# A change to a kernel

A Trainium2 kernel in raw Bass. Each change is traced through the code before it is run; then its result is given, and at the end why.

## The inputs

From the reference program:

~~~python
kernel_name = 'mk_lm_tower_d1_tok_ids256_r4_a9478b'
~~~

The reference program's inputs, by name, type and shape:

~~~text
x: int32 [128, 128]
L0_tok_emb_table: float32 [25001, 64]
L0_tok_geo_table: float32 [25001, 64]
L0_tok_visit_table: float32 [25001, 24]
L0_tok_w_item: float32 [64, 64]
L0_tok_b_item: float32 [64]
L0_tok_w_geo: float32 [64, 64]
L0_tok_b_geo: float32 [64]
L0_tok_w_visit: float32 [24, 64]
L0_tok_b_visit: float32 [64]
L0_tok_w_fuse: float32 [192, 64]
L0_tok_b_fuse: float32 [64]
L0_tok_ln_gamma: float32 [64]
L0_tok_ln_beta: float32 [64]
L0_attn_Wq: float32 [64, 64]
L0_attn_bq: float32 [64]
L0_attn_Wk: float32 [64, 64]
L0_attn_bk: float32 [64]
L0_attn_Wv: float32 [64, 64]
L0_attn_bv: float32 [64]
L0_attn_Wo: float32 [64, 64]
L0_attn_bo: float32 [64]
L0_ffn_attention_mask: float32 [8, 1, 1, 1024]
L0_ffn_wr: float32 [64, 1]
L0_ffn_br: float32 [1]
L0_ffn_w1: float32 [64, 256]
L0_ffn_b1: float32 [256]
L0_ffn_w2: float32 [256, 64]
L0_ffn_b2: float32 [64]
~~~

## The kernel

This version passes the check below. Parts that the changes do not touch are left out, as marked.

~~~python
from contextlib import ExitStack
import concourse.bass as bass
from concourse import mybir
F32 = mybir.dt.float32
F32R = mybir.dt.float32r
BF16 = mybir.dt.bfloat16
I32 = mybir.dt.int32
ALU = mybir.AluOpType
ACT = mybir.ActivationFunctionType
AX = mybir.AxisListType.X
P = 128
D = 64
VD = 24
FEAT = 2 * D + VD
HEADS = 4
HD = D // HEADS
HID = 4 * D
GB = 4
NG = P // GB
GT = GB * P
KEEP = P // 2 - 1
LN_EPS = 1e-5
SCALE = HD ** -0.5
LOWEST = -3.0e38
FIRST = 4
OC = 16
_COLS = [
# ... lines 28 to 37 left out
PACKED = _at
SPLIT = COL["w_1"][1]
def build(nc, ids, table, packed, out):
    with ExitStack() as ctx:
        def sb(name, shape, dt=F32):
            return ctx.enter_context(nc.sbuf_tensor(name, shape, dt))
        def sem(name):
            return ctx.enter_context(nc.semaphore(name))
# ... lines 46 to 49 left out
        hi = {n: w_hi[:, COL[n][0]:COL[n][1]] for n in ("w_q", "w_k", "w_v", "w_1")}
        lo = {n: w_lo[:, COL[n][0]:COL[n][1]] for n in ("w_q", "w_k", "w_v", "w_1")}
        wo_part = sb("wo_part", [P, 3, D], BF16)
        wo_rest = sb("wo_rest", [P, 2, D])
        ident = w["ident"]
        ident_bf = sb("ident_bf", [P, P], BF16)
        ones_r = sb("ones_r", [P, P], F32R)
# ... lines 57 to 62 left out
        R = sb("R", [P, P, D])
        Y = sb("Y", [P, P, D])
        W = sb("W", [P, P])
        idx = [sb(f"idx{p}", [P, GB], I32) for p in range(2)]
        G = [sb(f"G{p}", [P, GB, FEAT]) for p in range(2)]
# ... lines 68 to 89 left out
        V = [sb(f"V{p}", [P, GB, HEADS, HD + 1]) for p in range(2)]
# ... lines 91 to 96 left out
        o_t = sb("o_t", [P, GT], BF16)
        x3 = sb("x3", [P, GB, D])
        x3s = sb("x3s", [P, GB, 2, D], F32R)
        x3t = sb("x3t", [P, GT], F32R)
        xw = sb("xw", [P, GB, D])
        hid = sb("hid", [P, 2, GT])
        wt_rank = sb("wt_rank", [P, P])
        left = sb("left", [P, P])
        top = sb("top", [P, 8])
        over = sb("over", [P, P])
        equal = sb("equal", [P, P])
        order = sb("order", [P, P])
        room = sb("room", [P, 1])
        coef_t = sb("coef_t", [P, P])
        coef = sb("coef", [P, P])
        bank = [ctx.enter_context(nc.psum_tensor(f"bank{n}", [P, 512], F32)) for n in range(8)]
# ... lines 113 to 119 left out
        S = {n: sem(n) for n in (
# ... lines 121 to 132 left out
        wT_ready, topk_step, coefT_ready, cT_ready, coef_ready = (
            sem(n) for n in ("wT_ready", "topk_step", "coefT_ready", "cT_ready", "coef_ready"))
        scaled, summed, pool_scaled, pool_summed = (
            sem(n) for n in ("scaled", "summed", "pool_scaled", "pool_summed"))
        stored = sem("stored")
        passed = sem("passed")
        def wait(eng, name, per, g, k=None, alone=False):
            k = per if k is None else k
            if type(g) is int:
                if g < 0:
                    return
                if g >= NG:
                    g, k = NG - 1, per
            eng.wait_ge(S[name], g * per + k)
            if alone and type(g) is not int:
                eng.sem_inc(passed, 1)
        def on(g):
            return type(g) is not int or 0 <= g < NG
        def of(tile, g):
            return tile[:, bass.ds(g * GB, GB)]
        def pipeline(eng, step, ahead=2):
            turns = (NG - ahead - FIRST) // 2
            for i in range(-2, FIRST):
                step(i, i % 2, i // 2)
            with eng.Fori(0, turns) as t:
                for odd in range(2):
                    step(t * 2 + (FIRST + odd), odd, t + FIRST // 2)
            for i in range(FIRST + 2 * turns, NG + 2):
                step(i, i % 2, i // 2)
        block = ctx.enter_context(nc.Block())
        @block.sync
        def _(sp):
            sp.dma_start(ids_sb[:, :], ids).then_inc(ids_in, 16)
            sp.dma_start(wt[:, :], packed).then_inc(consts_in, 16)
            sp.wait_ge(zeros_ready, 4)
            sp.wait_ge(bd_zeros_ready, 1)
            def step(i, odd, half):
                b, c = i + 1, i
                if on(c):
                    wait(sp, "max_t_ready", 1, c)
                    wait(sp, "st_ready", GB, c - 1)
                    sp.dma_start(max_row[0:1, :, :].rearrange("p b (h q) -> p (b h) q", h=HEADS
                                                              ).bitcast(F32),
                                 max_t[:, :].bitcast(F32)).then_inc(S["max_row_in"], 16)
                if on(b):
                    wait(sp, "kh_ready", 1, b)
                    wait(sp, "s_ready", GB, b - 1)
                    for h in range(HEADS):
                        rows = slice(32 * h, 32 * h + 32)
                        sp.dma_start(k_bd[rows, :, h, :].bitcast(F32),
                                     k_hi[1 - odd][rows, :].rearrange("p (b k) -> p b k", b=GB
                                                                      ).bitcast(F32)
                                     ).then_inc(S["k_bd_in"], 16)
                    wait(sp, "qs_ready", 1, b)
                    wait(sp, "st_ready", GB, b - 2)
                    for h in range(HEADS):
                        rows = slice(32 * h, 32 * h + 32)
                        sp.dma_start(q_bd[1 - odd][rows, :, h, :].bitcast(F32),
                                     q_s[rows, :].rearrange("p (b q) -> p b q", b=GB).bitcast(F32)
                                     ).then_inc(S["q_bd_in"], 16)
            pipeline(sp, step)
            for n in range(P // OC):
                if n % 4 == 3:
                    sp.wait_ge(pool_summed, n // 4 + 1)
                else:
                    sp.wait_ge(summed, n - n // 4 + 1)
                part = slice(n * OC, (n + 1) * OC)
                sp.dma_start(out[part, :, :].rearrange("b t d -> t b d"), R[:, part, :]
                             ).then_inc(stored, 16)
            sp.wait_ge(stored, 16 * (P // OC))
        @block.gpsimd
        def _(pool):
            def fetch(g, par):
                pool.tensor_copy(idx[par][:, :], of(idx_all, g)).then_inc(S["idx_ready"], 1)
                wait(pool, "idx_ready", 1, g, alone=True)
                wait(pool, "gt_ready", 1, g - 2, alone=True)
                wait(pool, "gv_ready", 1, g - 2, alone=True)
                wait(pool, "u_ready", 1, g - 2, alone=True)
                for b in range(GB):
                    pool.indirect_dma_start(
                        G[par][:, b, :], None, table,
                        bass.IndirectOffsetOnAxis(ap=idx[par][:, b:b + 1], axis=0),
                    ).then_inc(gathered[par], 16)
            def rstd(mv, rs, src, dst, g):
                wait(pool, src, 1, g, alone=True)
                pool.tensor_scalar(rs[:, :], mv[:, :, 1], LN_EPS, None, ALU.add
                                   ).then_inc(S[dst], 1)
                wait(pool, dst, 2, g, 1, alone=True)
                pool.tensor_tensor(rs[:, :], rs[:, :], minus_half[:, :], ALU.pow
                                   ).then_inc(S[dst], 1)
            def visit(g, par, g_half):
                pool.wait_ge(gathered[par], g_half * 64 + 64)
                wait(pool, "vt_ready", 1, g - 1, alone=True)
                pool.tensor_copy(gv[:, :, :], G[par][:, :, 2 * D:FEAT]).then_inc(S["gv_ready"], 1)
# ... lines 227 to 239 left out
            def step(i, odd, half):
                a, d, nxt = i + 2, i - 2, i + 3
                if on(d):
                    rstd(mv3, rs3, "mv3_ready", "rs3_ready", d)
                if on(nxt):
                    fetch(nxt, 1 - odd)
                if on(d):
                    wait(pool, "x3_ready", 1, d, alone=True)
                    wait(pool, "w_ready", 1, d - 1, alone=True)
                    pool.tensor_tensor(xw[:, :, :], x3[:, :, :],
                                       w["wr"].unsqueeze(1).to_broadcast([P, GB, D]), ALU.mult
                                       ).then_inc(S["xw_ready"], 1)
                    pool.tensor_tensor(of(R, d), of(R, d), x3[:, :, :], ALU.add
                                       ).then_inc(S["r_ready"], 1)
                if on(a):
                    wait(pool, "h1_ready", 1, a - 1, alone=True)
                    pool.tensor_tensor(
                        u0[:, :, :], of(valid, a).unsqueeze(2).to_broadcast([P, GB, D]),
                        b_tenth[:, :].unsqueeze(1).to_broadcast([P, GB, D]), ALU.mult
                    ).then_inc(S["u0_ready"], 1)
                    wait(pool, "u0_ready", 1, a, alone=True)
                    pool.tensor_tensor(u[:, :, :], u0[:, :, :], G[odd][:, :, 0:D], ALU.add
                                       ).then_inc(S["u_ready"], 1)
                if on(nxt):
                    visit(nxt, 1 - odd, half + 1 + odd)
                if on(a):
                    rstd(mv1, rs1, "mv1_ready", "rs1_ready", a)
                    wait(pool, "rs1_ready", 2, a, alone=True)
                    pool.tensor_tensor(rs1[:, :], rs1[:, :], of(valid, a), ALU.mult
                                       ).then_inc(S["rm1_ready"], 1)
                if on(a):
                    rstd(mv2, rs2, "mv2_ready", "rs2_ready", a)
            pipeline(pool, step, ahead=3)
            pool.wait_ge(coef_ready, 1)
            wait(pool, "y_ready", 1, NG - 1, alone=True)
            wait(pool, "r_ready", 1, NG - 1, alone=True)
            for m, n in enumerate(range(3, P // OC, 4)):
                part = slice(n * OC, (n + 1) * OC)
                pool.tensor_tensor(Y[:, part, :], Y[:, part, :],
                                   coef[:, part].unsqueeze(2).to_broadcast([P, OC, D]), ALU.mult
                                   ).then_inc(pool_scaled, 1)
                pool.wait_ge(pool_scaled, m + 1)
                pool.tensor_tensor(R[:, part, :], R[:, part, :], Y[:, part, :], ALU.add
                                   ).then_inc(pool_summed, 1)
        @block.scalar
        def _(act):
            act.wait_ge(consts_ready, 1)
            act.wait_ge(zeros_ready, 3)
            def step(i, odd, half):
                a, b, c, e, d = i + 2, i + 1, i, i - 1, i - 2
                if on(a):
                    wait(act, "gt_ready", 1, a)
                    act.activation(ig_in[:, :], bank[4][:, :], ACT.Copy).then_inc(S["gt_out"], 1)
                    wait(act, "vt_ready", 1, a)
                    act.activation(vi_in[0:GB * VD, :], bank[5][0:GB * VD, 0:P], ACT.Copy
                                   ).then_inc(S["vt_out"], 1)
                    wait(act, "ig_ready", 1, a)
                    act.activation(cat[:, :], bank[6][:, :], ACT.Gelu, bias=w["b_ig"]
                                   ).then_inc(S["cat_ready"], 1)
                    wait(act, "vi_ready", 1, a)
                    act.activation(catv[:, :], bank[7][:, 0:2 * P], ACT.Gelu, bias=w["b_vi"]
                                   ).then_inc(S["catv_ready"], 1)
                if on(a):
                    wait(act, "fu_ready", 1, a)
                    wait(act, "ft_ready", 1, a - 1)
                    act.activation(fused[:, :], bank[6][:, 0:2 * P], ACT.Gelu, bias=w["b_fu"]
                                   ).then_inc(S["fused_ready"], 1)
                if on(c):
                    wait(act, "mt_ready", 1, c)
                    wait(act, "max_row_in", 16, c - 1)
                    act.activation(max_t[:, :], bank[0][0:GB * HEADS, 0:P], ACT.Copy
                                   ).then_inc(S["max_t_ready"], 1)
                if on(b):
                    wait(act, "xt_ready", 1, b)
                    wait(act, "v_ready", 1, b - 1)
                    act.activation(x2t[:, :], bank[4][:, :], ACT.Copy).then_inc(S["x2t_ready"], 1)
                if on(d):
                    wait(act, "x3t_ready", 1, d)
                    act.activation(x3t[:, :], bank[7][:, :], ACT.Copy).then_inc(S["x3t_out"], 1)
                if on(b):
                    wait(act, "q_ready", 1, b)
                    wait(act, "qs_ready", 1, b - 1)
                    act.activation(q_mask[:, :].bitcast(F32R), bank[4][:, :], ACT.Identity,
                                   bias=bq_lo[:, :], scale=w["lo_row"]).then_inc(S["qm_ready"], 1)
                    wait(act, "k_ready", 1, b)
                    wait(act, "st_ready", GB, b - 2)
                    wait(act, "k_bd_in", 64, b - 2)
                    act.activation(k_hi[1 - odd][:, :], bank[3][:, :], ACT.Identity,
                                   bias=w["b_k"]).then_inc(S["kh_ready"], 1)
                if on(d):
                    wait(act, "f2_ready", 1, d - 1)
                    for m in range(2):
                        wait(act, "f1_ready", 2, d, m + 1)
                        act.activation(hid[:, m, :], bank[7 - m][:, :], ACT.Gelu_apprx_tanh,
                                       bias=w["b_1"][:, m:m + 1]).then_inc(S["hid_ready"], 1)
                for s in range(GB):
                    if on(c):
                        wait(act, "pv_ready", 1, c - 1)
                        wait(act, "st_ready", GB, c, s + 1)
                        act.activation(prob[:, s, :, :].rearrange("p h q -> p (h q)"),
                                       bank[s][:, :], ACT.Exp, scale=SCALE
                                       ).then_inc(S["prob_ready"], 1)
                    if s == 1 and on(e):
                        wait(act, "ot_ready", 1, e)
                        wait(act, "wo_ready", 1, e - 1)
                        act.activation(o_t[:, :], bank[5][:, 0:GT // 2].bitcast(BF16), ACT.Copy
                                       ).then_inc(S["o_t_ready"], 1)
            pipeline(act, step)
        @block.vector
        def _(dve):
# ... lines 350 to 379 left out
            def stats(src, st, mv, st_done, mv_done, g):
                for b in range(GB):
                    last = dve.bn_stats(st[:, b, :], src(b))
                last.then_inc(S[st_done], 1)
                wait(dve, st_done, 1, g, alone=True)
                for b in range(GB):
                    last = dve.bn_aggr(mv[:, b, :], st[:, b, :])
                last.then_inc(S[mv_done], 1)
            def normalize(dst, src, mv, rs, done, g):
                for b in range(GB):
                    last = dve.tensor_scalar(dst[:, b, :], src(b), mv[:, b, 0:1], rs[:, b:b + 1],
                                             ALU.subtract, ALU.mult)
                last.then_inc(S[done], 1)
            def split(dst, src, hi_done, lo_done, g):
                dve.tensor_copy(dst[:, :, 0, :], src[:, :, :]).then_inc(S[hi_done], 1)
                wait(dve, hi_done, 1, g)
                dve.tensor_tensor(dst[:, :, 1, :], src[:, :, :], dst[:, :, 0, :].bitcast(F32),
                                  ALU.subtract).then_inc(S[lo_done], 1)
            def kept(g):
                return lambda s: R[:, bass.ds(g * GB + s, 1), :].rearrange("p b d -> p (b d)")
            ft = bank[5][:, 0:GB * D].rearrange("p (b d) -> p b d", b=GB)
            n = [setup_steps]
            def done(ins):
                n[0] += 1
                ins.then_inc(topk_step, 1)
                dve.wait_ge(topk_step, n[0])
            def select():
                dve.wait_ge(wT_ready, 1)
                done(dve.tensor_scalar(wt_rank[:, :], bank[0][:, 0:P], w["br"], None, ALU.add))
                done(dve.tensor_copy(left[:, :], wt_rank[:, :]))
                for _ in range(KEEP // 8):
                    done(dve.max(top[:, :], left[:, :]))
                    done(dve.match_replace(left[:, :], top[:, :], left[:, :], LOWEST))
                done(dve.max(top[:, :], left[:, :]))
                least = top[:, KEEP % 8 - 1:KEEP % 8]
                done(dve.tensor_scalar(over[:, :], wt_rank[:, :], least, None, ALU.is_gt))
                done(dve.tensor_scalar(equal[:, :], wt_rank[:, :], least, None, ALU.is_equal))
                done(dve.tensor_tensor_scan(order[:, :], ones_r[:, :].bitcast(F32), equal[:, :], 0.0,
                                            ALU.mult, ALU.add))
                done(dve.tensor_reduce(room[:, :], over[:, :], AX, ALU.add, negate=True))
                done(dve.tensor_scalar(room[:, :], room[:, :], float(KEEP), None, ALU.add))
                done(dve.scalar_tensor_tensor(order[:, :], order[:, :], room[:, :], equal[:, :],
                                              ALU.is_le, ALU.mult))
                done(dve.tensor_tensor(order[:, :], order[:, :], over[:, :], ALU.add))
                dve.tensor_tensor(coef_t[:, :], order[:, :], wt_rank[:, :], ALU.mult
                                  ).then_inc(coefT_ready, 1)
            def step(i, odd, half):
                a, b, c, e, d = i + 2, i + 1, i, i - 1, i - 2
                if on(d):
                    wait(dve, "wo_ready", 1, d)
                    dve.tensor_tensor(of(R, d), of(R, d),
                                      bank[6][:, 0:GB * D].rearrange("p (b d) -> p b d", b=GB),
                                      ALU.add).then_inc(S["h2_ready"], 1)
                    wait(dve, "h2_ready", 1, d, alone=True)
                    stats(kept(d), st3, mv3, "st3_ready", "mv3_ready", d)
                if on(c):
                    for s in range(GB):
                        wait(dve, "s_ready", GB, c, s + 1)
                        dve.tensor_reduce(neg_max[:, HEADS * s:HEADS * s + HEADS],
                                          bank[s][:, :].rearrange("p (h k) -> p h k", h=HEADS),
                                          AX, ALU.max, negate=True).then_inc(S["max_ready"], 1)
                if on(b):
                    wait(dve, "rs2_ready", 2, b)
# ... lines 443 to 446 left out
                if on(d):
                    wait(dve, "rs3_ready", 2, d)
                    wait(dve, "r_ready", 1, d - 1)
                    normalize(x3, kept(d), mv3, rs3, "x3_ready", d)
                    wait(dve, "x3_ready", 1, d)
# ... lines 452 to 495 left out
                if on(a):
# ... lines 497 to 502 left out
                    last.then_inc(S["h1_ready"], 1)
                    wait(dve, "h1_ready", 1, a, alone=True)
                    stats(kept(a), st2, mv2, "st2_ready", "mv2_ready", a)
                if type(d) is int and d == NG - 1:
                    select()
                if on(d):
                    wait(dve, "f2_ready", 1, d)
                    dve.tensor_tensor(
                        of(Y, d), bank[7][:, 0:GB * D].rearrange("p (b d) -> p b d", b=GB),
                        w["b2"].unsqueeze(1).to_broadcast([P, GB, D]), ALU.add
                    ).then_inc(S["y_ready"], 1)
            pipeline(dve, step)
            dve.wait_ge(cT_ready, 1)
            dve.tensor_copy(coef[:, :], bank[1][:, 0:P]).then_inc(coef_ready, 1)
            dve.wait_ge(coef_ready, 1)
            wait(dve, "r_ready", 1, NG - 1)
            m = 0
            for k in range(P // OC):
                if k % 4 == 3:
                    continue
                part = slice(k * OC, (k + 1) * OC)
                dve.tensor_tensor(Y[:, part, :], Y[:, part, :],
                                  coef[:, part].unsqueeze(2).to_broadcast([P, OC, D]), ALU.mult
                                  ).then_inc(scaled, 1)
                m += 1
                dve.wait_ge(scaled, m)
                dve.tensor_tensor(R[:, part, :], R[:, part, :], Y[:, part, :], ALU.add
                                  ).then_inc(summed, 1)
        @block.tensor
        def _(pe):
# ... lines 533 to 535 left out
            def values(e, odd, seqs):
                for s in seqs:
                    for h in range(HEADS):
                        at = (s * HEADS + h) * (HD + 1)
                        last = mm(bank[5][:, at:at + HD + 1], prob[:, s, h, :],
                                  V[1 - odd][:, s, h, :], start=True, stop=True)
                return last
            def scores_t(c, odd, seqs):
                for s in seqs:
                    tok = slice(s * P, (s + 1) * P)
                    q = q_bd[odd][:, s, :, :].rearrange("p h q -> p (h q)")
                    mm(bank[s][:, :], k_hi[odd][:, tok], q, start=True, stop=False)
                    mm(bank[s][:, :], k_lo[odd][:, tok], q, start=False, stop=False)
                    mm(bank[s][:, :], ones_r[:, :], max_row[:, s, :], start=False, stop=True
                       ).then_inc(S["st_ready"], 1)
            def step(i, odd, half):
                a, b, c, e, d = i + 2, i + 1, i, i - 1, i - 2
                if on(a):
# ... lines 554 to 583 left out
                if on(a):
                    wait(pe, "vt_out", 1, a)
                    wait(pe, "y_ready", 1, a - 5)
                    for n in range(2):
                        last = mm(bank[7][:, n * P:(n + 1) * P],
# ... lines 589 to 593 left out
                if on(e):
                    values(e, odd, (2,))
# ... lines 596 to 603 left out
                if on(c):
                    wait(pe, "max_ready", GB, c)
                    mm(bank[0][:, 0:P], neg_max[:, :], ident, start=True, stop=True,
                       is_transpose=True).then_inc(S["mt_ready"], 1)
                if on(b):
                    wait(pe, "x2s_ready", 1, b)
# ... lines 610 to 615 left out
                if on(e):
                    values(e, odd, (3,)).then_inc(S["pv_ready"], 1)
                if on(d):
                    wait(pe, "x3s_ready", 1, d)
                    wait(pe, "catv_ready", 1, d + 4)
                    for s in range(GB):
                        last = mm(bank[7][:, s * P:(s + 1) * P],
# ... lines 623 to 635 left out
                if on(d):
                    wait(pe, "x3t_out", 1, d)
                    wait(pe, "fused_ready", 1, d + 4)
                    for m in range(2):
                        cols = slice(m * P, (m + 1) * P)
                        mm(bank[7 - m][:, :], hi["w_1"][:, cols], x3t[:, :], start=True, stop=False)
                        mm(bank[7 - m][:, :], lo["w_1"][:, cols], x3t[:, :], start=False, stop=True
                           ).then_inc(S["f1_ready"], 1)
                if type(d) is int and d == NG - 1:
                    wait(pe, "w_ready", 1, d)
                    mm(bank[0][:, 0:P], W[:, :], ident, start=True, stop=True, is_transpose=True
                       ).then_inc(wT_ready, 1)
                if on(a):
                    wait(pe, "fused_ready", 1, a)
                    wait(pe, "o_ready", 1, a - 3)
                    for n in range(2):
                        last = mm(bank[5][:, n * P:(n + 1) * P], fused[:, n * P:(n + 1) * P],
# ... lines 653 to 670 left out
                if on(e):
                    wait(pe, "o_ready", 1, e)
                    wait(pe, "t1_ready", 1, e + 3)
                    for s in range(GB):
                        last = mm(bank[5][:, s * P // 2:(s + 1) * P // 2].bitcast(BF16),
                                  o[:, s, :], ident_bf[:, :], start=True, stop=True,
                                  is_transpose=True)
                    last.then_inc(S["ot_ready"], 1)
                if on(d):
                    wait(pe, "hid_ready", 2, d)
                    for s in range(GB):
                        for m in range(2):
                            last = mm(bank[7][:, s * D:(s + 1) * D], hid[:, m, s * P:(s + 1) * P],
                                      w["w_2"][:, m * D:(m + 1) * D], start=(m == 0), stop=(m == 1))
                    last.then_inc(S["f2_ready"], 1)
                if on(e):
                    wait(pe, "o_t_ready", 1, e)
                    wait(pe, "hid_ready", 2, e - 1)
                    for s in range(GB):
                        for n in range(3):
                            last = mm(bank[6][:, s * D:(s + 1) * D],
                                      o_t[0:D + 1, s * P:(s + 1) * P], wo_part[0:D + 1, n, :],
                                      start=(n == 0), stop=(n == 2))
                    last.then_inc(S["wo_ready"], 1)
            pipeline(pe, step)
            pe.wait_ge(coefT_ready, 1)
            mm(bank[1][:, 0:P], coef_t[:, :], ident, start=True, stop=True, is_transpose=True
               ).then_inc(cT_ready, 1)
def kernel(x, L0_tok_emb_table, L0_tok_geo_table, L0_tok_visit_table, L0_tok_w_item,
           L0_tok_b_item, L0_tok_w_geo, L0_tok_b_geo, L0_tok_w_visit, L0_tok_b_visit,
           L0_tok_w_fuse, L0_tok_b_fuse, L0_tok_ln_gamma, L0_tok_ln_beta, L0_attn_Wq, L0_attn_bq,
           L0_attn_Wk, L0_attn_bk, L0_attn_Wv, L0_attn_bv, L0_attn_Wo, L0_attn_bo,
           L0_ffn_attention_mask, L0_ffn_wr, L0_ffn_br, L0_ffn_w1, L0_ffn_b1, L0_ffn_w2,
           L0_ffn_b2):
    import numpy as np
    import concourse.bacc as bacc
    from concourse.bass_utils import run_bass_kernel_spmd
    c = {n: np.zeros((P, b - a), np.float32) for n, (a, b) in COL.items()}
    def per_head(wt):
        wt = wt.reshape(wt.shape[0], HEADS, 1, HD)
        return np.broadcast_to(wt, (wt.shape[0], HEADS, 2, HD)).reshape(wt.shape[0], P)
    for n, src in (("w_q", L0_attn_Wq), ("w_k", L0_attn_Wk)):
        c[n][:D] = c[n][D:] = per_head(np.asarray(src).T)
    c["w_v"][:D] = c["w_v"][D:] = np.asarray(L0_attn_Wv).T
    c["w_1"][:D] = c["w_1"][D:] = np.asarray(L0_ffn_w1)
    c["w_ig"][:D, :D] = np.asarray(L0_tok_w_item)
    c["w_ig"][D:, D:] = np.asarray(L0_tok_w_geo)
    for s in range(GB):
        at = (s // 2) * P + (s % 2) * D
        c["w_vi"][s * VD:(s + 1) * VD, at:at + D] = np.asarray(L0_tok_w_visit)
    wf = np.asarray(L0_tok_w_fuse)
    c["w_fe"][:, :D] = c["w_fo"][:, D:] = wf[:P]
    c["w_fv"][:D, :D] = c["w_fv"][D:, D:] = wf[P:]
    c["w_2"][:, :D], c["w_2"][:, D:] = np.asarray(L0_ffn_w2)[:P], np.asarray(L0_ffn_w2)[P:]
    c["w_o"][:D], c["w_o"][D] = np.asarray(L0_attn_Wo).T, np.asarray(L0_attn_bo)
    c["ident"][:] = np.eye(P, dtype=np.float32)
    for n, src in (("gamma", L0_tok_ln_gamma), ("beta", L0_tok_ln_beta), ("bv", L0_attn_bv),
                   ("b2", L0_ffn_b2), ("wr", L0_ffn_wr), ("br", L0_ffn_br)):
        c[n][:] = np.asarray(src).reshape(1, -1)
    c["b_ig"][:D, 0], c["b_ig"][D:, 0] = np.asarray(L0_tok_b_item), np.asarray(L0_tok_b_geo)
    for n, src in (("b_vi", L0_tok_b_visit), ("b_fu", L0_tok_b_fuse)):
        c[n][:D, 0] = c[n][D:, 0] = np.asarray(src)
    for n, src in (("b_q", L0_attn_bq), ("b_k", L0_attn_bk)):
        c[n][:, 0] = per_head(np.asarray(src).reshape(1, D))[0]
    c["b_1"][:, 0], c["b_1"][:, 1] = np.asarray(L0_ffn_b1)[:P], np.asarray(L0_ffn_b1)[P:]
    c["lo_row"][:, 0] = np.arange(P) // HD % 2
    arrays = {
        "ids": np.ascontiguousarray(np.asarray(x).T),
        "table": np.concatenate([np.asarray(L0_tok_emb_table), np.asarray(L0_tok_geo_table),
                                 np.asarray(L0_tok_visit_table)], axis=1),
        "packed": np.concatenate([c[n] for n, _ in _COLS], axis=1),
    }
    nc = bacc.Bacc("TRN2", target_bir_lowering=False, num_devices=1)
    args = [nc.dram_tensor(n, a.shape, mybir.dt.from_np(a.dtype), kind="ExternalInput").ap()
            for n, a in arrays.items()]
    out = nc.dram_tensor("out", (P, P, D), F32, kind="ExternalOutput").ap()
    build(nc, *args, out)
    r = run_bass_kernel_spmd(nc, [arrays], core_ids=[0])
    return r.results[0]["out"]
~~~

## The check

Each version is built for the chip and then run in the instruction-level simulator with its race detector on. The run must end, and the outputs must be finite and agree with the reference within bounds. A version can fail by a data race, a semaphore race, a deadlock, NaN or inf, wrong values, a read of memory that it has not written, or a refusal by the build. The simulator fills memory that was never written with NaN and refuses most reads of bytes that still belong to an earlier tile. The race detector takes semaphore waits and drains, with what follows from them, as order. Queue order serves between TensorE's matmuls and transposes, except in the row-tile case below; on another engine it does not order a compute instruction's write after an earlier compute instruction's read, whatever the distance. It also counts as data races, when nothing orders them, two engines on one PSUM bank and 32-partition quadrant, reads included; two matmuls from different row tiles of one tiling mode into one bank and quadrant; and two Pool instructions in which different Q7 cores both read or both write the same 16 partitions, the cores being counted from each operand's start partition. A wait on an engine's compute instruction covers its earlier compute instructions. Most reads of SBUF or PSUM bytes last written under another tensor's name are refused, padding included.

## Change 1, to the kernel above

~~~diff
--- before.py
+++ after.py
@@ -23,7 +23,13 @@
 SCALE = HD ** -0.5
 LOWEST = -3.0e38
 FIRST = 4
-OC = 16
+TAIL = P - GB * 4
+PARTS = ((0, TAIL), (TAIL, P))
+DVE_SUMS = ((0, 16), (16, 16), (32, 16), (48, 16), (TAIL, 8), (TAIL + 8, 4))
+POOL_SUMS = ((64, 8), (72, 8), (80, 8), (88, 8), (96, 8), (104, 8), (TAIL + 12, 4))
+ACT_SCALES = (1, 3)
+STORES = "DPDDPPPPPDDPD"
+SPLIT_ROUNDS = 3
 _COLS = [
     ("w_q", P), ("w_k", P), ("w_v", D), ("w_1", HID),
     ("w_ig", P), ("w_vi", 2 * P), ("w_fe", P), ("w_fo", P), ("w_fv", P), ("w_2", 2 * D),
@@ -134,6 +140,7 @@
             sem(n) for n in ("wT_ready", "topk_step", "coefT_ready", "cT_ready", "coef_ready"))
         scaled, summed, pool_scaled, pool_summed = (
             sem(n) for n in ("scaled", "summed", "pool_scaled", "pool_summed"))
+        act_scaled = sem("act_scaled")
         stored = sem("stored")
         passed = sem("passed")
         def wait(eng, name, per, g, k=None, alone=False):
@@ -159,6 +166,12 @@
                     step(t * 2 + (FIRST + odd), odd, t + FIRST // 2)
             for i in range(FIRST + 2 * turns, NG + 2):
                 step(i, i % 2, i // 2)
+        def late(i):
+            return type(i) is int and i >= NG
+        def ffn_bank(d, n):
+            return bank[2 - n] if late(d + 1) else bank[7 - n]
+        def wo_bank(e):
+            return bank[3] if late(e + 1) else bank[6]
         block = ctx.enter_context(nc.Block())
         @block.sync
         def _(sp):
@@ -191,15 +204,20 @@
                                      q_s[rows, :].rearrange("p (b q) -> p b q", b=GB).bitcast(F32)
                                      ).then_inc(S["q_bd_in"], 16)
             pipeline(sp, step)
-            for n in range(P // OC):
-                if n % 4 == 3:
-                    sp.wait_ge(pool_summed, n // 4 + 1)
+            def store(first, count):
+                sp.dma_start(out[first:first + count, :, :].rearrange("b t d -> t b d"),
+                             R[:, first:first + count, :]).then_inc(stored, 16)
+            n_dve = n_pool = 0
+            for who in STORES:
+                if who == "D":
+                    sp.wait_ge(summed, n_dve + 1)
+                    store(*DVE_SUMS[n_dve])
+                    n_dve += 1
                 else:
-                    sp.wait_ge(summed, n - n // 4 + 1)
-                part = slice(n * OC, (n + 1) * OC)
-                sp.dma_start(out[part, :, :].rearrange("b t d -> t b d"), R[:, part, :]
-                             ).then_inc(stored, 16)
-            sp.wait_ge(stored, 16 * (P // OC))
+                    sp.wait_ge(pool_summed, n_pool + 1)
+                    store(*POOL_SUMS[n_pool])
+                    n_pool += 1
+            sp.wait_ge(stored, 16 * len(STORES))
         @block.gpsimd
         def _(pool):
             def fetch(g, par):
@@ -237,6 +255,15 @@
             visit(0, 0, 0)
             pool.memset(max_row[:, :, :].bitcast(F32), 0.0).then_inc(zeros_ready, 1)
             pool.wait_ge(consts_ready, 1)
+            def add_routed(n):
+                first, count = POOL_SUMS[n]
+                part = slice(first, first + count)
+                pool.tensor_tensor(Y[:, part, :], Y[:, part, :],
+                                   coef[:, part].unsqueeze(2).to_broadcast([P, count, D]),
+                                   ALU.mult).then_inc(pool_scaled, 1)
+                pool.wait_ge(pool_scaled, n + 1)
+                pool.tensor_tensor(R[:, part, :], R[:, part, :], Y[:, part, :], ALU.add
+                                   ).then_inc(pool_summed, 1)
             def step(i, odd, half):
                 a, d, nxt = i + 2, i - 2, i + 3
                 if on(d):
@@ -269,22 +296,31 @@
                                        ).then_inc(S["rm1_ready"], 1)
                 if on(a):
                     rstd(mv2, rs2, "mv2_ready", "rs2_ready", a)
+                if late(i):
+                    pool.wait_ge(coef_ready, 1)
+                    wait(pool, "y_ready", 1, TAIL // GB - 1)
+                    for n in (range(1) if i == NG else range(1, len(POOL_SUMS) - 1)):
+                        add_routed(n)
             pipeline(pool, step, ahead=3)
-            pool.wait_ge(coef_ready, 1)
-            wait(pool, "y_ready", 1, NG - 1, alone=True)
-            wait(pool, "r_ready", 1, NG - 1, alone=True)
-            for m, n in enumerate(range(3, P // OC, 4)):
-                part = slice(n * OC, (n + 1) * OC)
-                pool.tensor_tensor(Y[:, part, :], Y[:, part, :],
-                                   coef[:, part].unsqueeze(2).to_broadcast([P, OC, D]), ALU.mult
-                                   ).then_inc(pool_scaled, 1)
-                pool.wait_ge(pool_scaled, m + 1)
-                pool.tensor_tensor(R[:, part, :], R[:, part, :], Y[:, part, :], ALU.add
-                                   ).then_inc(pool_summed, 1)
+            pool.wait_ge(coef_ready, 2)
+            wait(pool, "y_ready", 1, NG - 1)
+            add_routed(len(POOL_SUMS) - 1)
         @block.scalar
         def _(act):
+            def scale_routed(n):
+                act.wait_ge(coef_ready, 1)
+                wait(act, "y_ready", 1, TAIL // GB - 1)
+                first, count = DVE_SUMS[n]
+                for q in range(first, first + count):
+                    last = act.activation(Y[:, q, :], Y[:, q, :], ACT.Copy, scale=coef[:, q:q + 1])
+                last.then_inc(act_scaled, 1)
             act.wait_ge(consts_ready, 1)
             act.wait_ge(zeros_ready, 3)
+            def attention_out(e):
+                wait(act, "ot_ready", 1, e)
+                wait(act, "wo_ready", 1, e - 1)
+                act.activation(o_t[:, :], bank[5][:, 0:GT // 2].bitcast(BF16), ACT.Copy
+                               ).then_inc(S["o_t_ready"], 1)
             def step(i, odd, half):
                 a, b, c, e, d = i + 2, i + 1, i, i - 1, i - 2
                 if on(a):
@@ -313,9 +349,14 @@
                     wait(act, "xt_ready", 1, b)
                     wait(act, "v_ready", 1, b - 1)
                     act.activation(x2t[:, :], bank[4][:, :], ACT.Copy).then_inc(S["x2t_ready"], 1)
+                if late(i):
+                    scale_routed(ACT_SCALES[i - NG])
                 if on(d):
                     wait(act, "x3t_ready", 1, d)
-                    act.activation(x3t[:, :], bank[7][:, :], ACT.Copy).then_inc(S["x3t_out"], 1)
+                    act.activation(x3t[:, :], ffn_bank(d, 0)[:, :], ACT.Copy
+                                   ).then_inc(S["x3t_out"], 1)
+                if on(e) and late(i):
+                    attention_out(e)
                 if on(b):
                     wait(act, "q_ready", 1, b)
                     wait(act, "qs_ready", 1, b - 1)
@@ -330,7 +371,7 @@
                     wait(act, "f2_ready", 1, d - 1)
                     for m in range(2):
                         wait(act, "f1_ready", 2, d, m + 1)
-                        act.activation(hid[:, m, :], bank[7 - m][:, :], ACT.Gelu_apprx_tanh,
+                        act.activation(hid[:, m, :], ffn_bank(d, m)[:, :], ACT.Gelu_apprx_tanh,
                                        bias=w["b_1"][:, m:m + 1]).then_inc(S["hid_ready"], 1)
                 for s in range(GB):
                     if on(c):
@@ -339,11 +380,8 @@
                         act.activation(prob[:, s, :, :].rearrange("p h q -> p (h q)"),
                                        bank[s][:, :], ACT.Exp, scale=SCALE
                                        ).then_inc(S["prob_ready"], 1)
-                    if s == 1 and on(e):
-                        wait(act, "ot_ready", 1, e)
-                        wait(act, "wo_ready", 1, e - 1)
-                        act.activation(o_t[:, :], bank[5][:, 0:GT // 2].bitcast(BF16), ACT.Copy
-                                       ).then_inc(S["o_t_ready"], 1)
+                    if s == 1 and on(e) and not late(i):
+                        attention_out(e)
             pipeline(act, step)
         @block.vector
         def _(dve):
@@ -403,32 +441,63 @@
                 n[0] += 1
                 ins.then_inc(topk_step, 1)
                 dve.wait_ge(topk_step, n[0])
-            def select():
-                dve.wait_ge(wT_ready, 1)
-                done(dve.tensor_scalar(wt_rank[:, :], bank[0][:, 0:P], w["br"], None, ALU.add))
-                done(dve.tensor_copy(left[:, :], wt_rank[:, :]))
-                for _ in range(KEEP // 8):
-                    done(dve.max(top[:, :], left[:, :]))
-                    done(dve.match_replace(left[:, :], top[:, :], left[:, :], LOWEST))
-                done(dve.max(top[:, :], left[:, :]))
-                least = top[:, KEEP % 8 - 1:KEEP % 8]
-                done(dve.tensor_scalar(over[:, :], wt_rank[:, :], least, None, ALU.is_gt))
-                done(dve.tensor_scalar(equal[:, :], wt_rank[:, :], least, None, ALU.is_equal))
-                done(dve.tensor_tensor_scan(order[:, :], ones_r[:, :].bitcast(F32), equal[:, :], 0.0,
-                                            ALU.mult, ALU.add))
-                done(dve.tensor_reduce(room[:, :], over[:, :], AX, ALU.add, negate=True))
-                done(dve.tensor_scalar(room[:, :], room[:, :], float(KEEP), None, ALU.add))
-                done(dve.scalar_tensor_tensor(order[:, :], order[:, :], room[:, :], equal[:, :],
-                                              ALU.is_le, ALU.mult))
-                done(dve.tensor_tensor(order[:, :], order[:, :], over[:, :], ALU.add))
-                dve.tensor_tensor(coef_t[:, :], order[:, :], wt_rank[:, :], ALU.mult
+            def take_weights(part):
+                rows = slice(0, PARTS[part][1] - PARTS[part][0])
+                dve.wait_ge(wT_ready, part + 1)
+                done(dve.tensor_scalar(wt_rank[rows, :], bank[4 * (1 - part)][rows, 0:P],
+                                       w["br"][rows, :], None, ALU.add))
+            def rounds(part, r0, r1):
+                rows = slice(0, PARTS[part][1] - PARTS[part][0])
+                for r in range(r0, r1):
+                    src = left if r else wt_rank
+                    done(dve.max(top[rows, :], src[rows, :]))
+                    done(dve.match_replace(left[rows, :], top[rows, :], src[rows, :], LOWEST))
+            def select(part):
+                rows = slice(0, PARTS[part][1] - PARTS[part][0])
+                done(dve.max(top[rows, :], left[rows, :]))
+                least = top[rows, KEEP % 8 - 1:KEEP % 8]
+                dve.tensor_scalar(over[rows, :], wt_rank[rows, :], least, None, ALU.is_gt)
+                done(dve.tensor_scalar(equal[rows, :], wt_rank[rows, :], least, None,
+                                       ALU.is_equal))
+                dve.tensor_reduce(room[rows, :], over[rows, :], AX, ALU.add, negate=True)
+                done(dve.tensor_tensor_scan(order[rows, :], ones_r[rows, :].bitcast(F32),
+                                            equal[rows, :], 0.0, ALU.mult, ALU.add))
+                done(dve.tensor_scalar(room[rows, :], room[rows, :], float(KEEP), None, ALU.add))
+                done(dve.scalar_tensor_tensor(order[rows, :], order[rows, :], room[rows, :],
+                                              equal[rows, :], ALU.is_le, ALU.mult))
+                done(dve.tensor_tensor(order[rows, :], order[rows, :], over[rows, :], ALU.add))
+                dve.tensor_tensor(coef_t[rows, :], order[rows, :], wt_rank[rows, :], ALU.mult
                                   ).then_inc(coefT_ready, 1)
+            def take_coef(part):
+                dve.wait_ge(cT_ready, part + 1)
+                first, end = PARTS[part]
+                dve.tensor_copy(coef[:, first:end], bank[4][:, 0:end - first]
+                                ).then_inc(coef_ready, 1)
+                dve.wait_ge(coef_ready, part + 1)
+            def add_routed(n):
+                first, count = DVE_SUMS[n]
+                part = slice(first, first + count)
+                if n in ACT_SCALES:
+                    dve.wait_ge(act_scaled, ACT_SCALES.index(n) + 1)
+                else:
+                    dve.tensor_tensor(Y[:, part, :], Y[:, part, :],
+                                      coef[:, part].unsqueeze(2).to_broadcast([P, count, D]),
+                                      ALU.mult).then_inc(scaled, 1)
+                    dve.wait_ge(scaled, n + 1 - sum(m < n for m in ACT_SCALES))
+                dve.tensor_tensor(R[:, part, :], R[:, part, :], Y[:, part, :], ALU.add
+                                  ).then_inc(summed, 1)
+            def ffn_out(d):
+                wait(dve, "f2_ready", 1, d)
+                dve.tensor_tensor(
+                    of(Y, d), ffn_bank(d, 0)[:, 0:GB * D].rearrange("p (b d) -> p b d", b=GB),
+                    w["b2"].unsqueeze(1).to_broadcast([P, GB, D]), ALU.add
+                ).then_inc(S["y_ready"], 1)
             def step(i, odd, half):
                 a, b, c, e, d = i + 2, i + 1, i, i - 1, i - 2
                 if on(d):
                     wait(dve, "wo_ready", 1, d)
                     dve.tensor_tensor(of(R, d), of(R, d),
-                                      bank[6][:, 0:GB * D].rearrange("p (b d) -> p b d", b=GB),
+                                      wo_bank(d)[:, 0:GB * D].rearrange("p (b d) -> p b d", b=GB),
                                       ALU.add).then_inc(S["h2_ready"], 1)
                     wait(dve, "h2_ready", 1, d, alone=True)
                     stats(kept(d), st3, mv3, "st3_ready", "mv3_ready", d)
@@ -438,12 +507,16 @@
                         dve.tensor_reduce(neg_max[:, HEADS * s:HEADS * s + HEADS],
                                           bank[s][:, :].rearrange("p (h k) -> p h k", h=HEADS),
                                           AX, ALU.max, negate=True).then_inc(S["max_ready"], 1)
+                if type(i) is int and i == NG - 2:
+                    take_weights(0)
                 if on(b):
                     wait(dve, "rs2_ready", 2, b)
                     normalize(x2, kept(b), mv2, rs2, "x2_ready", b)
                     wait(dve, "x2_ready", 1, b)
                     wait(dve, "xt_ready", 1, b - 1)
                     split(x2s, x2, "x2h_ready", "x2s_ready", b)
+                if type(i) is int and i == NG + 1:
+                    add_routed(1)
                 if on(d):
                     wait(dve, "rs3_ready", 2, d)
                     wait(dve, "r_ready", 1, d - 1)
@@ -503,36 +576,65 @@
                     last.then_inc(S["h1_ready"], 1)
                     wait(dve, "h1_ready", 1, a, alone=True)
                     stats(kept(a), st2, mv2, "st2_ready", "mv2_ready", a)
-                if type(d) is int and d == NG - 1:
-                    select()
-                if on(d):
-                    wait(dve, "f2_ready", 1, d)
-                    dve.tensor_tensor(
-                        of(Y, d), bank[7][:, 0:GB * D].rearrange("p (b d) -> p b d", b=GB),
-                        w["b2"].unsqueeze(1).to_broadcast([P, GB, D]), ALU.add
-                    ).then_inc(S["y_ready"], 1)
+                if type(i) is int and i == NG - 2:
+                    rounds(0, 0, SPLIT_ROUNDS)
+                if type(i) is int and i == NG - 1:
+                    rounds(0, SPLIT_ROUNDS, KEEP // 8)
+                    select(0)
+                if on(d) and not late(i):
+                    ffn_out(d)
+                if type(i) is int and i == NG - 1:
+                    take_coef(0)
+                    wait(dve, "r_ready", 1, TAIL // GB - 1)
+                if type(i) is int and i == NG:
+                    add_routed(0)
             pipeline(dve, step)
-            dve.wait_ge(cT_ready, 1)
-            dve.tensor_copy(coef[:, :], bank[1][:, 0:P]).then_inc(coef_ready, 1)
-            dve.wait_ge(coef_ready, 1)
+            add_routed(2)
+            take_weights(1)
+            rounds(1, 0, KEEP // 8)
+            select(1)
+            add_routed(3)
+            ffn_out(NG - 2)
+            ffn_out(NG - 1)
+            take_coef(1)
             wait(dve, "r_ready", 1, NG - 1)
-            m = 0
-            for k in range(P // OC):
-                if k % 4 == 3:
-                    continue
-                part = slice(k * OC, (k + 1) * OC)
-                dve.tensor_tensor(Y[:, part, :], Y[:, part, :],
-                                  coef[:, part].unsqueeze(2).to_broadcast([P, OC, D]), ALU.mult
-                                  ).then_inc(scaled, 1)
-                m += 1
-                dve.wait_ge(scaled, m)
-                dve.tensor_tensor(R[:, part, :], R[:, part, :], Y[:, part, :], ALU.add
-                                  ).then_inc(summed, 1)
+            add_routed(4)
+            add_routed(5)
         @block.tensor
         def _(pe):
             pe.wait_ge(consts_ready, 1)
             pe.wait_ge(zeros_ready, 3)
             mm = nc.tensor.matmul
+            def attention_t(e):
+                wait(pe, "o_ready", 1, e)
+                wait(pe, "t1_ready", 1, e + 3)
+                for s in range(GB):
+                    last = mm(bank[5][:, s * P // 2:(s + 1) * P // 2].bitcast(BF16),
+                              o[:, s, :], ident_bf[:, :], start=True, stop=True,
+                              is_transpose=True)
+                last.then_inc(S["ot_ready"], 1)
+            def project(e):
+                wait(pe, "o_t_ready", 1, e)
+                if late(e + 1):
+                    wait(pe, "prob_ready", GB, e)
+                else:
+                    wait(pe, "hid_ready", 2, e - 1)
+                for s in range(GB):
+                    for n in range(3):
+                        last = mm(wo_bank(e)[:, s * D:(s + 1) * D],
+                                  o_t[0:D + 1, s * P:(s + 1) * P], wo_part[0:D + 1, n, :],
+                                  start=(n == 0), stop=(n == 2))
+                last.then_inc(S["wo_ready"], 1)
+            def weights_t(part):
+                first, end = PARTS[part]
+                wait(pe, "w_ready", 1, end // GB - 1)
+                mm(bank[4 * (1 - part)][0:end - first, 0:P], W[:, first:end], ident,
+                   start=True, stop=True, is_transpose=True).then_inc(wT_ready, 1)
+            def coefficients(part):
+                rows = slice(0, PARTS[part][1] - PARTS[part][0])
+                pe.wait_ge(coefT_ready, part + 1)
+                mm(bank[4][:, rows], coef_t[rows, :], ident[rows, rows],
+                   start=True, stop=True, is_transpose=True).then_inc(cT_ready, 1)
             def values(e, odd, seqs):
                 for s in seqs:
                     for h in range(HEADS):
@@ -550,6 +652,10 @@
                        ).then_inc(S["st_ready"], 1)
             def step(i, odd, half):
                 a, b, c, e, d = i + 2, i + 1, i, i - 1, i - 2
+                if type(i) is int and i == NG - 2:
+                    weights_t(0)
+                if type(i) is int and i == NG + 1:
+                    weights_t(1)
                 if on(a):
                     pe.wait_ge(gathered[odd], (half + 1) * 64 + 64)
                     wait(pe, "v_out", 1, a - 2)
@@ -591,8 +697,6 @@
                     last.then_inc(S["vi_ready"], 1)
                 if on(e):
                     values(e, odd, (1,))
-                if on(e):
-                    values(e, odd, (2,))
                 if on(a):
                     wait(pe, "catv_ready", 1, a)
                     mm(bank[6][:, 0:2 * P], w["w_fv"], catv[:, :], start=True, stop=False)
@@ -601,6 +705,8 @@
                                   cat[:, :].rearrange("p (r s q) -> p s r q", r=2, s=2)[:, n],
                                   start=False, stop=(n == 1))
                     last.then_inc(S["fu_ready"], 1)
+                if on(e):
+                    values(e, odd, (2,))
                 if on(c):
                     wait(pe, "max_ready", GB, c)
                     mm(bank[0][:, 0:P], neg_max[:, :], ident, start=True, stop=True,
@@ -619,7 +725,7 @@
                     wait(pe, "x3s_ready", 1, d)
                     wait(pe, "catv_ready", 1, d + 4)
                     for s in range(GB):
-                        last = mm(bank[7][:, s * P:(s + 1) * P],
+                        last = mm(ffn_bank(d, 0)[:, s * P:(s + 1) * P],
                                   x3s[:, s, :, :].rearrange("p k d -> p (k d)").bitcast(F32),
                                   ident, start=True, stop=True, is_transpose=True)
                     last.then_inc(S["x3t_ready"], 1)
@@ -633,18 +739,19 @@
                     mm(bank[3][:, :], hi["w_k"], x2t[:, :], start=True, stop=False)
                     mm(bank[3][:, :], lo["w_k"], x2t[:, :], start=False, stop=True
                        ).then_inc(S["k_ready"], 1)
+                if on(e) and late(i):
+                    attention_t(e)
+                    project(e)
                 if on(d):
                     wait(pe, "x3t_out", 1, d)
                     wait(pe, "fused_ready", 1, d + 4)
                     for m in range(2):
                         cols = slice(m * P, (m + 1) * P)
-                        mm(bank[7 - m][:, :], hi["w_1"][:, cols], x3t[:, :], start=True, stop=False)
-                        mm(bank[7 - m][:, :], lo["w_1"][:, cols], x3t[:, :], start=False, stop=True
+                        mm(ffn_bank(d, m)[:, :], hi["w_1"][:, cols], x3t[:, :],
+                           start=True, stop=False)
+                        mm(ffn_bank(d, m)[:, :], lo["w_1"][:, cols], x3t[:, :],
+                           start=False, stop=True
                            ).then_inc(S["f1_ready"], 1)
-                if type(d) is int and d == NG - 1:
-                    wait(pe, "w_ready", 1, d)
-                    mm(bank[0][:, 0:P], W[:, :], ident, start=True, stop=True, is_transpose=True
-                       ).then_inc(wT_ready, 1)
                 if on(a):
                     wait(pe, "fused_ready", 1, a)
                     wait(pe, "o_ready", 1, a - 3)
@@ -668,34 +775,21 @@
                     scores_t(c, odd, (1, 2))
                     wait(pe, "kl_ready", 1, c + 1)
                     scores_t(c, odd, (3,))
-                if on(e):
-                    wait(pe, "o_ready", 1, e)
-                    wait(pe, "t1_ready", 1, e + 3)
-                    for s in range(GB):
-                        last = mm(bank[5][:, s * P // 2:(s + 1) * P // 2].bitcast(BF16),
-                                  o[:, s, :], ident_bf[:, :], start=True, stop=True,
-                                  is_transpose=True)
-                    last.then_inc(S["ot_ready"], 1)
+                if on(e) and not late(i):
+                    attention_t(e)
                 if on(d):
                     wait(pe, "hid_ready", 2, d)
                     for s in range(GB):
                         for m in range(2):
-                            last = mm(bank[7][:, s * D:(s + 1) * D], hid[:, m, s * P:(s + 1) * P],
-                                      w["w_2"][:, m * D:(m + 1) * D], start=(m == 0), stop=(m == 1))
+                            last = mm(ffn_bank(d, 0)[:, s * D:(s + 1) * D],
+                                      hid[:, m, s * P:(s + 1) * P], w["w_2"][:, m * D:(m + 1) * D], start=(m == 0), stop=(m == 1))
                     last.then_inc(S["f2_ready"], 1)
-                if on(e):
-                    wait(pe, "o_t_ready", 1, e)
-                    wait(pe, "hid_ready", 2, e - 1)
-                    for s in range(GB):
-                        for n in range(3):
-                            last = mm(bank[6][:, s * D:(s + 1) * D],
-                                      o_t[0:D + 1, s * P:(s + 1) * P], wo_part[0:D + 1, n, :],
-                                      start=(n == 0), stop=(n == 2))
-                    last.then_inc(S["wo_ready"], 1)
+                if on(e) and not late(i):
+                    project(e)
+                if type(i) is int and i == NG - 1:
+                    coefficients(0)
             pipeline(pe, step)
-            pe.wait_ge(coefT_ready, 1)
-            mm(bank[1][:, 0:P], coef_t[:, :], ident, start=True, stop=True, is_transpose=True
-               ).then_inc(cT_ready, 1)
+            coefficients(1)
 def kernel(x, L0_tok_emb_table, L0_tok_geo_table, L0_tok_visit_table, L0_tok_w_item,
            L0_tok_b_item, L0_tok_w_geo, L0_tok_b_geo, L0_tok_w_visit, L0_tok_b_visit,
            L0_tok_w_fuse, L0_tok_b_fuse, L0_tok_ln_gamma, L0_tok_ln_beta, L0_attn_Wq, L0_attn_bq,
~~~

### Trace

1. Diff in order.
- Constants: `TAIL` = 112, `PARTS` = (0,112),(112,128), `DVE_SUMS`, `POOL_SUMS`, `STORES`.
- New semaphore `act_scaled`; helpers `late`, `ffn_bank` (banks 2/1 or 7/6), `wo_bank` (3 or 6).
- sync: stores follow `STORES`.
- gpsimd: `add_routed` in steps 32 and 33 and at the end.
- scalar: `scale_routed`, `attention_out`, bank choice.
- vector: selection cut into two parts, `ffn_out`, `take_coef`, `add_routed`; `wT_ready`, `coefT_ready`, `cT_ready`, `coef_ready` now count to 2.
- tensor: `attention_t`, `project`, `weights_t` (banks 4, 0), `coefficients` (bank 4); `values(e, odd, (2,))` moves after the `fu` matmuls.

2. Coverage. DVE takes 0..63, 112..119, 120..123. Pool takes 64..111 in six eights and 124..127. Together these are 0..127, once each. `STORES` has six D and seven P, 13 stores, and the last wait is 16*13. Each store waits `summed` or `pool_summed` at its own index plus one, and the sums run in that index order. No gap here.

3. Trips. With ahead=2, turns = 13, so the loop covers i = 4..29 and 30..33 are ints. With ahead=3 on Pool, turns = 12 and 28..33 are ints. So `type(i) is int and i == NG - 2` is reached, and `late` is true for 32 and 33. `late(d + 1)` holds only for d = 31, and `late(e + 1)` only for e = 31, the same on all three engines that use them.

4. Bank 3 for wo(31). PE step 32: `attention_t(31)`, then `project(31)`, which waits `prob_ready` at GB for e = 31, that is all four Exp reads of banks 0..3. DVE's max reads are earlier, through `max_ready`. DVE reads bank 3 in step 33 after `wo_ready`. No later writer of bank 3 is printed. Ordered.

5. Banks 2 and 1 for d = 31. PE writes x3t(31) in step 33, after step 32's `prob_ready` wait. ACT copies bank 2, f1 writes after `x3t_out`, ACT reads 2 and 1, f2 writes bank 2 after `hid_ready`, and `ffn_out(31)` reads bank 2. Meanwhile `ffn_out(30)`, delayed past the pipeline, still reads bank 7; x3t(31) no longer goes there. Does x3t(30) in step 32 overwrite bank 7 before `ffn_out(29)`? That runs in DVE step 31, before x3s(30), whose semaphore PE awaits. Closed.

6. Deadlock around step 32. PE: x3t(30), `attention_t(31)`, `project(31)`, f1(30). ACT: scale, x3t copy, `attention_out(31)`, hid(30). The orders match. `scale_routed` needs `coef_ready` 1, from DVE step 31, which needs `coefficients(0)` at the end of PE step 31; that needs only ACT's step 31 and DVE work ahead of `take_coef(0)`. `weights_t(1)` opens PE step 33 and waits `w_ready` of 31; on the printed lines DVE's and Pool's work towards it needs wo(31) and `act_scaled` 1, both from step 32. The W reduction itself is left out. No printed cycle.

7. Selection counts. KEEP = 63, seven rounds of 8 remove 56, and `top[rows, 6:7]` is the 63rd. Round 0 reads `wt_rank` and writes `left`, so the dropped copy is not needed. Rounds 0..2 in step 30 and 3..6 in step 31 share `left` and `top`, untouched between. `over` has no increment, but the wait on `equal` after it covers it; `room` is likewise covered by the scan's wait.

8. Reuse by part 1. Rows 0:16 of `wt_rank` are rewritten while part 0's `coef_t` product read them: `take_coef(0)` waited `cT_ready` 1, which PE gives after `coefT_ready` 1. The same wait covers PE's read of `coef_t`. Both are closed.

9. Transpose shapes. `W[:, 0:112]` gives [112,128] in bank 4; `W[:, 112:128]` gives [16,128] in bank 0; `coef_t[0:112,:]` with a 112-square identity gives [128,112]; the 16-row form gives [128,16]. All fit 512 columns and start at partition 0, so no second row tile is involved.

10. Bank 4 in step 30. `weights_t(0)` writes `bank[4]` after waiting `w_ready` of 27 only. Does an earlier reader remain? V(30)'s evacuation, behind `v_out`, is in left-out lines; PE's printed `v_out` wait sits under `on(a)`, false for a = 32. GpSimd cannot read PSUM, and no printed ACT instruction raises `v_out`, so the reader is DVE in step 29. `w_ready` 27 or PE's waits on `kl_ready` 30, `o_ready` 28 and `t1_ready` 31 in step 29 cover it if those increments follow that read; the order is left out. Afterwards `take_weights(0)` precedes x2s(31) on DVE, and xt(31) waits `x2s_ready`. This side is closed; the first is open on unseen lines.

11. Bank 4 for coefficients. The last earlier reads are in DVE step 30, before the `coefT_ready` of step 31. Part 1's write waits `coefT_ready` 2, after `take_coef(0)`. Ordered.

12. Y, R and coef. `scale_routed` multiplies sequences 16..31 and 48..63 after `coef_ready` 1 and y(27); DVE waits `act_scaled` 1 and 2. Scale by a [P,1] pointer is an operand the Trainium skill grants ACTIVATE, and no pointer bias is given. `scaled` waits are 1, 2, 3, 4 for n = 0, 2, 4, 5.
Pool lost its `r_ready` wait: does its R sum follow its own R write? `coef_ready` 1 follows DVE's wait on r(28) in step 31, which covers groups 16..27. For 124..127, the `pool_scaled` wait comes after r(31) on Pool and covers it. DVE waits r(27) and r(31) before its own sums. y(31) is awaited by Pool, and `coef_ready` 2 covers Y(28..30) for DVE.

13. The moved `values` of s = 2 stays between s = 1 and s = 3 in PE order and only goes later, past `catv_ready`, so its earlier waits still hold. `fu` in bank 6 still follows `catv_ready`, which follows ACT's cat read. Nothing breaks.

14. Weighing. The printed tail is ordered throughout; the riskiest new access is the bank 4 write of `weights_t(0)`, closed for its successor by `x2s_ready` and for its predecessor only through DVE order in left-out lines. A PSUM race there is the one remaining fault candidate. The forecast is a pass.

Verdict before the run: it passes the check (chance of passing: 77 in 100).

### Result

The version passed the check.

## Why change 1 passed

A near version deadlocked:

~~~text
DeadlockException: Deadlock detected!
simulate(): machine quiescent with 43 timeline(s) still parked — deadlock:
  core 0 I-1226: parked on SemWait { wait: SyncWait { sync_type: semaphore, id: 172, ant_name: Some("f1_ready"), wait_mode: sem_ge_imm, wait_value: Some(61), wait_reg: None }, receive_overhead_ns: 8 }
  core 0 I-208: parked on SemWait { wait: SyncWait { sync_type: semaphore, id: 184, ant_name: Some("pool_summed"), wait_mode: sem_ge_imm, wait_value: Some(2), wait_reg: None }, receive_overhead_ns: 0 }
[cut]
~~~

From that version to this one (the hunks that bear on the fault; 13 others are left out):

~~~diff
--- before.py
+++ after.py
@@ -599,5 +616,8 @@
             def project(e):
                 wait(pe, "o_t_ready", 1, e)
-                wait(pe, "hid_ready", 2, e - 1)
+                if late(e + 1):
+                    wait(pe, "prob_ready", GB, e)
+                else:
+                    wait(pe, "hid_ready", 2, e - 1)
                 for s in range(GB):
                     for n in range(3):
~~~

The easiest break is PE step 32 (e = 31, d = 30), where `attention_t(e)` and `project(e)` now stand before the f1 matmuls of d = 30.

In the near version `project` always ran `wait(pe, "hid_ready", 2, e - 1)`, that is `hid_ready` at 62. ACT raises those increments only after `wait(act, "f1_ready", 2, d, m + 1)`, which for d = 30, m = 0 is 61. PE issues f1(30) after `project(31)`. PE waits for ACT and ACT for PE. I-1226, parked on `f1_ready` 61, fits; PE's own parked wait is not in the uncut lines, so PE's half is read from the printed hunk and the passing version's step order. I-208, `pool_summed` 2, is likely a follower: in the passing version Pool reaches that sum only in step 33, after work depending on wo(31). There the store queue would stop first at `summed` 2, also behind wo(31), so the near version's order of sums or stores must differ in hunks not shown.

The passing version takes `wait(pe, "prob_ready", GB, e)` (128) when `late(e + 1)`. Those Exp reads are in ACT step 31, so no cycle forms. The wait is also the right guard: `wo_bank(31)` is bank 3, which Exp reads, while hid(30) reads banks 7 and 6. In the kernel before the change the `hid_ready` wait was safe because `project` came after f1.

The rule, from the code: an in-order queue must not wait on a result that needs its own later instruction.

On a chip. No chip run of this version is shown, and a pass in the simulator leaves that open.

The trace in hindsight. The forecast was right. Step 6 decided it, with step 4's `prob_ready` wait; step 6 lists the PE and ACT orders without saying that replacing the `hid_ready` wait is what keeps `project(31)` off f1(30).

One slip: step 6, "needs only ACT's step 31 and DVE work". DVE step 31 also waits `rs3_ready` for d = 29, which Pool raises. The conclusion stands.

Step 10's choice of a DVE reader for V(30), step 11's "last earlier reads are in DVE step 30", step 6's W reduction and part of step 13 rest on left-out lines; step 11 also passes over ACT's step-30 reads of bank 4. The pass settles step 10's bank 4 doubt for the simulator only. The other recounted numbers hold.

To carry over. When a block is moved earlier on one engine's queue, check each wait inside it against the instructions it now precedes, and where its output bank changes, derive the wait from that bank's actual last reader.
